# A change to a kernel

A Trainium2 kernel in Tile for eight cores. Each change is traced through the code before it is run; then its result is given, and at the end why.

## The inputs

From the reference program:

~~~python
kernel_name = 'mk_sandwich_d1_jaxref_r8_681cf9'
_drawn_inputs = setup_float32
def setup_float32(seed: int=0):
    np.random.seed(seed)
    _w = jnp.asarray
    def _L0_attn_setup():
        import jax, jax.numpy as jnp
        import numpy as np
        H = 16
        NB = 64
        NH = 6
        key = jax.random.key(0)
        k = jax.random.split(key, 6)
        E = 128
        B, S = (2, 256)
        return {'x': jax.random.normal(k[0], (B, S, E), jnp.float32), 'Wq': jax.random.normal(k[1], (E, E), jnp.float32) * E ** (-0.5), 'bq': jax.random.normal(k[2], (E,), jnp.float32) * 0.02, 'Wv': jax.random.normal(k[3], (E, E), jnp.float32) * E ** (-0.5), 'bv': jax.random.normal(k[4], (E,), jnp.float32) * 0.02, 'hyperplanes': jax.random.normal(k[5], (E // H + 1, NH), jnp.float32)}
    _L0_attn_in = _L0_attn_setup()
    def _L0_ffn_setup():
        import jax, jax.numpy as jnp
        import numpy as np
        D_IN, D_HID = (128, 512)
        def _ternary(key, shape):
            return jax.random.randint(key, shape, -1, 2).astype(jnp.float32)
        def _tlin(x, w, s):
            return jnp.einsum('bsi,oi->bso', x, w) * s
        key = jax.random.key(0)
        ks = jax.random.split(key, 12)
        inv = lambda fan: 1.0 / np.sqrt(fan).astype(np.float32)
        return {'x': jax.random.normal(ks[0], (4, 256, D_IN), dtype=jnp.float32), 'w1_w': _ternary(ks[1], (D_HID, D_IN)), 'w1_s': jax.random.uniform(ks[2], (D_HID,), dtype=jnp.float32) * inv(D_IN), 'w2_w': _ternary(ks[3], (D_HID, D_IN)), 'w2_s': jax.random.uniform(ks[4], (D_HID,), dtype=jnp.float32) * inv(D_IN), 'h1_w': _ternary(ks[5], (D_HID, D_HID)), 'h1_s': jax.random.uniform(ks[6], (D_HID,), dtype=jnp.float32) * inv(D_HID), 'h2_w': _ternary(ks[7], (D_HID, D_HID)), 'h2_s': jax.random.uniform(ks[8], (D_HID,), dtype=jnp.float32) * inv(D_HID), 'w3_w': _ternary(ks[9], (D_IN, D_HID)), 'w3_s': jax.random.uniform(ks[10], (D_IN,), dtype=jnp.float32) * inv(D_HID)}
    _L0_ffn_in = _L0_ffn_setup()
    _d = {'L0_attn_x': _L0_attn_in['x'], 'L0_attn_Wq': _L0_attn_in['Wq'], 'L0_attn_bq': _L0_attn_in['bq'], 'L0_attn_Wv': _L0_attn_in['Wv'], 'L0_attn_bv': _L0_attn_in['bv'], 'L0_attn_hyperplanes': _L0_attn_in['hyperplanes'], 'L0_ffn_w1_w': _L0_ffn_in['w1_w'], 'L0_ffn_w1_s': _L0_ffn_in['w1_s'], 'L0_ffn_w2_w': _L0_ffn_in['w2_w'], 'L0_ffn_w2_s': _L0_ffn_in['w2_s'], 'L0_ffn_h1_w': _L0_ffn_in['h1_w'], 'L0_ffn_h1_s': _L0_ffn_in['h1_s'], 'L0_ffn_h2_w': _L0_ffn_in['h2_w'], 'L0_ffn_h2_s': _L0_ffn_in['h2_s'], 'L0_ffn_w3_w': _L0_ffn_in['w3_w'], 'L0_ffn_w3_s': _L0_ffn_in['w3_s']}
    _x0 = _d['L0_attn_x']
    _d['L0_attn_x'] = jax.random.normal(jax.random.fold_in(jax.random.key(0), 1), (16, 512, 128), dtype=_x0.dtype)
    del _x0
    return _d
def setup_float32(seed=0):
    import zlib
    import numpy as np
    out = dict(_drawn_inputs(seed))
    spreads = {}
    factors = {'L0_attn_bv': 3.199}
    for name, (base, spread) in spreads.items():
        noise = np.random.default_rng([zlib.crc32(name.encode()), seed]).standard_normal(out[name].shape)
        drawn = base * np.exp(spread * noise) if base else spread * noise
        out[name] = jnp.asarray(drawn.astype(out[name].dtype))
    for name, factor in factors.items():
        out[name] = (out[name] * factor).astype(out[name].dtype)
    return out
def setup_inputs():
    return {k: jnp.asarray(v).astype(jnp.bfloat16) for k, v in setup_float32(0).items()}
~~~

## The kernel

This version passes the check below. Parts that the changes do not touch are left out, as marked.

~~~python
import math
from concourse import mybir
import concourse.bass as bass
ALU = mybir.AluOpType
AF = mybir.ActivationFunctionType
AX = mybir.AxisListType
BF = mybir.dt.bfloat16
F32 = mybir.dt.float32
NB_ = 2
NT = 4
NH = 16
EPS = 1e-5
REC_LO, REC_HI = 1e-31, 1e31
BETA = math.sqrt(62.0 / math.sqrt(128.0))
def input_shard_spec():
    return {"L0_attn_x": (("core_a", "core_b", "hbm"), None, None)}
def kernel(tc, ins, outs):
    nc = tc.nc
    x_in = ins["L0_attn_x"]
    out = outs[0]
    from contextlib import ExitStack
    with ExitStack() as st:
# ... lines 23 to 25 left out
        dp = st.enter_context(tc.tile_pool(name="dram", bufs=1, space=bass.MemoryType.DRAM))
        arm_on = []
        def psS(dt=F32):
            if arm_on:
                return psM(dt)
            return pp.tile([128, 512 if dt == F32 else 1024], dt, name="s", bufs=4)
        def psA(dt=F32):
            return pp.tile([128, 512 if dt == F32 else 1024], dt, name="a", bufs=4)
        cyc = [0]
        def psF(dt=F32):
            if arm_on:
                return psM(dt)
            cyc[0] = (cyc[0] + 1) % 7
            return psA(dt) if cyc[0] % 2 else psS(dt)
        def psM(dt=F32):
            return pp.tile([128, 512 if dt == F32 else 1024], dt, name="s", bufs=4)
        x_sb = cp.tile([128, NB_, NT, 128], BF, name="x_sb")
        wqv = cp.tile([128, 2, 128], BF, name="wqv")
# ... lines 44 to 46 left out
        hyp = cp.tile([9, 6], BF, name="hyp")
        bqc = cp.tile([128, 1], BF, name="bqc")
        bvB = cp.tile([128, 128], BF, name="bvB")
# ... lines 50 to 54 left out
        ident = cp.tile([128, 128], BF, name="ident")
# ... lines 56 to 60 left out
        ones = cp.tile([128, 128], BF, name="ones")
        nc.vector.memset(ones[:], 1.0)
        x_w = cp.tile([128, 512], BF, name="x_w")
        nc.vector.memset(x_w[:], 0.0)
        cst = cp.tile([128, 8], F32, name="cst")
        for col, val in ((0, EPS), (1, math.log(BETA)), (2, 0.0), (3, -0.5)):
            nc.vector.memset(cst[:, col:col + 1], val)
        cmat = cp.tile([128, 128], BF, name="cmat")
        SelL = cp.tile([128, 2, 4, 4, 32], BF, name="SelL")
        SelR = cp.tile([128, 2, 4, 4, 32], BF, name="SelR")
        selm = cp.tile([16, 4, 4, 32], BF, name="selm")
        w6 = cp.tile([128, 6], BF, name="w6")
        Vp = cp.tile([128, NB_ * 4, NT, 4, 32], BF, name="Vp")
        Vf = Vp[:].rearrange("p g t r k -> p (g t r) k")
        bm = cp.tile([128, 16], BF, name="bm")
        HB = cp.tile([128, 16, 6], BF, name="HB")
        pw = cp.tile([96, 16], BF, name="pw")
        thr = cp.tile([96, 1], F32, name="thr")
        bq = cp.tile([128, 1], F32, name="bq")
        lones = cp.tile([128, 1], F32, name="lones")
        mk8 = cp.tile([8, 4], BF, name="mk8")
        hmask = cp.tile([128, 1], F32, name="hmask")
        selbv = cp.tile([128, 8, 4, 9], BF, name="selbv")
        wh = cp.tile([128, 256], BF, name="wh")
        wl = cp.tile([128, 128], BF, name="wl")
        rep8 = cp.tile([8, 8, 16], BF, name="rep8")
        perm = cp.tile([128, 8, 16], BF, name="perm")
        hrep = cp.tile([9, 16, 6], BF, name="hrep")
        O = cp.tile([128, NB_ * NT, 128], F32, name="O")
        x1 = cp.tile([128, NB_ * NT, 128], F32, name="x1")
        rec_all = cp.tile([128, NB_ * 4, NT, 4], F32, name="rec_all")
        BB = cp.tile([128, NB_ * NH, 512], BF, name="BB")
        BT = cp.tile([128, NB_ * 4, NT, 4], F32, name="BT")
        flag = cp.tile([1, 1], mybir.dt.int32, name="flag")
        def fill_L(b):
            n = 3 if b == 0 else 4
            (nc.vector if b == 0 else nc.gpsimd).tensor_scalar(La[:, 4 * b + 4 - n:4 * b + 4].rearrange("p k f -> p (k f)"), x_w[:, 0:1].to_broadcast([128, 512 * n]), lones[:], 1.0, ALU.add, ALU.mult)
        def consts_0():
            for n in range(6):
                nc.vector.memset(w6[:, n:n + 1], float(2 ** n))
            nc.vector.memset(Ra[:, 1:3], 0.0)
            nc.vector.tensor_scalar(cmat[:], ident[:], -1.0 / 128.0, None, ALU.add)
            nc.vector.tensor_reduce(out=lones[:], in_=id4[:, :, 24:25], axis=AX.XY, op=ALU.add)
            fill_L(0)
            nc.vector.tensor_copy(perm[:], ident[:].rearrange("p (h d) -> p d h", d=8))
            nc.vector.tensor_copy(rep8[:], ident[0:8, 0:8].unsqueeze(2).to_broadcast([8, 8, 16]))
            nc.vector.tensor_tensor(mk8[:], ident[0:8, 0:4], ident[0:8, 4:8], ALU.add)
        def consts_1():
            with nc.allow_low_precision(reason="one nonzero term"):
                nc.vector.tensor_reduce(out=bm[:], in_=ident[:].rearrange("p (d h) -> p h d", d=8), axis=AX.X, op=ALU.add)
            nc.vector.memset(Ra[:, 3:4], 0.0)
            nc.vector.tensor_reduce(out=hmask[:], in_=id4[:, :, 0:8], axis=AX.XY, op=ALU.add)
            nc.vector.tensor_scalar(hmask[:], hmask[:], 1.0 / 62.0, None, ALU.mult)
        def consts_p():
            nc.gpsimd.memset(SelL[:], 0.0)
            pwt = cp.tile([96, 16, 6], BF, name="pwt")
# ... lines 117 to 130 left out
        def warm(n):
            ps = psM()
            for _ in range(n):
                nc.tensor.matmul(ps[:], lhsT=ones[:], rhs=x_w[:], start=True, stop=True)
        def consts_w():
# ... lines 136 to 138 left out
            wT = wp.tile([128, 256], BF, name="wT", bufs=1)
# ... lines 140 to 145 left out
            yield
            nc.vector.tensor_tensor(wl[:], ps[:, 0:128], wh[:, 0:128], ALU.subtract)
        def consts_bq():
            ps = psA()
            nc.tensor.matmul(ps[:, 8:9], lhsT=perm[:].rearrange("p d h -> p (d h)"), rhs=bqc[:], start=True, stop=True, skip_group_check=True)
            yield
            nc.vector.tensor_scalar(bq[:], ps[:, 8:9], BETA, None, ALU.mult)
            yield
        def consts_a():
            nc.vector.tensor_copy(hrep[:], hyp[:].unsqueeze(1).to_broadcast([9, 16, 6]))
            ps = psS()
            nc.tensor.matmul(ps[:, 0:6], lhsT=rep8[:].rearrange("p d h -> p (d h)"), rhs=hyp[0:8, :],
                             start=True, stop=True, skip_group_check=True)
            nc.tensor.matmul(ps[0:96, 6:7], lhsT=hrep[:].rearrange("p h n -> p (h n)"), rhs=ident[0:9, 8:9],
                             start=True, stop=True, skip_group_check=True)
            yield
            nc.vector.tensor_tensor(HB[:], bm[:].unsqueeze(2).to_broadcast([128, 16, 6]),
                                    ps[:, 0:6].unsqueeze(1).to_broadcast([128, 16, 6]), ALU.mult)
            nc.vector.tensor_scalar(thr[:], ps[0:96, 6:7], -BETA, None, ALU.mult)
            yield
        def consts_b():
            sb4 = selbv[:, 0:4, :, 0:8]
            nc.gpsimd.tensor_tensor(sb4, bvB[:].rearrange("p (g r d) -> p g r d", g=4, r=4),
                                    id4[:, :, 8:9].unsqueeze(1).to_broadcast([128, 4, 4, 8]), ALU.mult)
            nc.gpsimd.tensor_tensor(sb4, sb4, id4[:, :, 0:8].unsqueeze(1).to_broadcast([128, 4, 4, 8]), ALU.add)
            nc.gpsimd.tensor_copy(selbv[:, 0:4, :, 8], id4[:, :, 8].unsqueeze(1).to_broadcast([128, 4, 4]))
            nc.gpsimd.memset(Vf[:, 64:], 0.0)
            nc.gpsimd.memset(Vf[:, 64:, 8:9], 1.0)
        def layernorm_stats(src, nt, name, bias_col, use_pool=False):
            mv = wp.tile([128, nt, 2], F32, name=name + "mv")
            stt = wp.tile([128, nt, 6], F32, name=name + "st")
# ... lines 177 to 180 left out
            rs = wp.tile([128, nt], F32, name=name + "rs")
            if use_pool:
                ve = wp.tile([128, nt], F32, name=name + "ve")
                nc.gpsimd.tensor_scalar(ve[:], mv[:, :, 1], EPS, None, ALU.add)
                nc.gpsimd.tensor_tensor(rs[:], ve[:], cst[:, 3:4].to_broadcast([128, nt]), ALU.pow)
            else:
                ln = wp.tile([128, nt], F32, name=name + "ln")
                nc.scalar.activation(ln[:], mv[:, :, 1], AF.Ln, bias=cst[:, 0:1])
                nc.scalar.activation(rs[:], ln[:], AF.Exp, bias=cst[:, bias_col:bias_col + 1], scale=-0.5)
            return mv, rs
        st_b = [dict(L=[None] * 4, R=[None] * 4, H=[None] * 4) for _ in range(NB_)]
        bk_dram = [dp.tile([16, 512], BF, name="bkd%d" % b) for b in range(NB_)]
        La = cp.tile([128, 4 * NB_, 512], BF, name="La")
        Lt = [La[:, 4 * b:4 * b + 4] for b in range(NB_)]
        Ra = cp.tile([128, 4 * NB_, 512], BF, name="Ra")
        Rt = [Ra[:, 4 * b:4 * b + 4] for b in range(NB_)]
        Ha = cp.tile([128, 4 * NB_, 512], BF, name="Ha")
        Ht = [Ha[:, 4 * b:4 * b + 4] for b in range(NB_)]
        dM = [dp.tile([16, 512], BF, name="dM%d" % b) for b in range(NB_)]
        dL = [dp.tile([24, 16, 512], BF, name="dL%d" % b) for b in range(NB_)]
        dR = [dp.tile([24, 16, 512], BF, name="dR%d" % b) for b in range(NB_)]
        dH = [dp.tile([8, 16, 512], BF, name="dH%d" % b) for b in range(NB_)]
        def evac_L(b, g, ps):
            nc.scalar.activation(Lt[b][:, g], ps[:], AF.Identity, bias=lones[:])
            nc.gpsimd.tensor_scalar(Ht[b][:, g], Lt[b][:, g], hmask[:], None, ALU.mult)
        def st_rows(dst, lo, src):
            nc.sync.dma_start(out=dst[lo:lo + 8].rearrange("d h f -> (d h) f"), in_=src[:])
        def ld_rows(t, n, src, g0):
            for r in range(4):
                nc.sync.dma_start(out=t[32 * r:32 * r + n, g0:4], in_=src[:].rearrange("k (g r) f -> r k g f", r=4)[r, :, g0:4])
        def mm_R(b, g, ps):
            S = st_b[b]
            nc.tensor.matmul(ps[:], lhsT=SelR[:, 0, g].rearrange("p r k -> p (r k)"), rhs=S["HI"][:], start=True, stop=False)
            nc.tensor.matmul(ps[:], lhsT=SelR[:, 1, g].rearrange("p r k -> p (r k)"), rhs=S["LO"][:], start=False, stop=False)
        def end_R(b, g, ps):
            nc.tensor.matmul(ps[:], lhsT=selm[:, g].rearrange("p r k -> p (r k)"), rhs=st_b[b]["mrow"][:], start=False, stop=True)
            nc.scalar.copy(Rt[b][:, g], ps[:])
        def prep(b):
            S = st_b[b]
# ... lines 220 to 223 left out
            xT = wp.tile([128, 512], BF, name="xT")
# ... lines 225 to 230 left out
            rs8 = wp.tile([128, 8], BF, name="rs8")
            nc.vector.tensor_copy(rs8[:, 0:4], rs[:])
            nc.vector.tensor_tensor(rs8[:, 4:8], rs[:], rs8[:, 0:4], ALU.subtract)
            rt = psF(BF)
            nc.tensor.transpose(rt[0:8, 0:128], rs8[:], ident[:])
            nc.tensor.matmul(pr[:], lhsT=wl[:], rhs=xT[:], start=False, stop=True)
            prs = wp.tile([128, 512], F32, name="prs", bufs=1)
            nc.scalar.copy(prs[:], pr[:])
            yield
            zr = wp.tile([8, NT, 128], BF, name="zr")
# ... lines 241 to 245 left out
            Pf = wp.tile([128, 512], F32, name="Pf", bufs=1)
            nc.vector.tensor_tensor(Pf[:], prs[:], rb_ps[:], ALU.mult)
            HI = cp.tile([128, 512], BF, name="HI%d" % b)
            LO = cp.tile([128, 512], BF, name="LO%d" % b)
            S["HI"], S["LO"] = HI, LO
            nc.scalar.activation(HI[:], Pf[:], AF.Identity, bias=bq[:])
            yield
            pm = wp.tile([128, 2], F32, name="pm")
            nc.vector.tensor_reduce(out=pm[:, 0:1], in_=HI[:], axis=AX.X, op=ALU.max)
            nc.vector.tensor_reduce(out=pm[:, 1:2], in_=HI[:], axis=AX.X, op=ALU.min)
            c1 = wp.tile([128, 512], BF, name="c1", bufs=1)
            c2 = wp.tile([128, 512], BF, name="c2", bufs=1)
            nc.vector.tensor_scalar(c1[:], HI[:], pm[:, 0:1], None, ALU.mult)
            nc.vector.tensor_scalar(c2[:], HI[:], pm[:, 1:2], None, ALU.mult)
            nc.vector.tensor_tensor(c1[:], c1[:], c2[:], ALU.max)
            sq = wp.tile([128, 512], BF, name="sq", bufs=1)
            nc.gpsimd.tensor_tensor(sq[:], HI[:], HI[:], ALU.mult)
            hd = wp.tile([128, 512], BF, name="hd", bufs=1)
            nc.gpsimd.tensor_scalar(hd[:], HI[:], 1.0 / 62.0, 1.0, ALU.mult, ALU.mult)
            nc.gpsimd.memset(Ha[:, 1:], 0.0)
            bp = psA()
            nc.tensor.matmul(bp[0:96, :], lhsT=HB[:].rearrange("p h n -> p (h n)"), rhs=HI[:], start=True, stop=False)
            Lps = psA()
            nc.tensor.matmul(Lps[:], lhsT=SelL[:, 0, 0].rearrange("p r k -> p (r k)"), rhs=HI[:], start=True, stop=False)
            ct = psS(BF)
            es = psS()
            for i in range(NT):
                nc.tensor.transpose(ct[:, 128 * i:128 * i + 128], c1[:, 128 * i:128 * i + 128], ident[:])
            for i in range(NT):
                nc.tensor.matmul(es[:, 16 * i:16 * i + 16], lhsT=sq[:, 128 * i:128 * i + 128], rhs=bm[:], start=(i == 0), stop=(i == 3), skip_group_check=True)
            nc.vector.scalar_tensor_tensor(LO[:], Pf[:], bq[:], HI[:], ALU.add, ALU.subtract)
            nc.tensor.matmul(bp[0:96, :], lhsT=HB[:].rearrange("p h n -> p (h n)"), rhs=LO[:], start=False, stop=True)
            nc.tensor.matmul(Lps[:], lhsT=SelL[:, 1, 0].rearrange("p r k -> p (r k)"), rhs=LO[:], start=False, stop=True)
            Rps = psA()
            mm_R(b, 0, Rps)
            nc.scalar.activation(Lt[b][:, 0], Lps[:], AF.Identity, bias=lones[:])
            g0 = 1
            for k, t in ((0, HI), (8, HI), (16, LO)):
                st_rows(dL[b], k, t)
            for k, t in ((0, HI), (8, LO), (16, HI)):
                st_rows(dR[b], k, t)
            ld_rows(Lt[b], 24, dL[b], g0)
            st_rows(dH[b], 0, hd)
            ld_rows(Rt[b], 24, dR[b], g0)
            ld_rows(Ht[b], 8, dH[b], g0)
            yield
            em = wp.tile([128, NT * 16], F32, name="em")
            em3 = em[:].rearrange("p (t h) -> p t h", t=4)
            nc.vector.tensor_reduce(out=em3, in_=ct[:, 0:512].rearrange("p (t d h) -> p t h d", t=4, d=8), axis=AX.X, op=ALU.max)
            nc.vector.tensor_tensor(em[:], em[:], es[:, 0:64], ALU.max)
            mn = wp.tile([128, NT, 16], BF, name="mn")
            nc.vector.tensor_scalar(mn[:].rearrange("p t h -> p (t h)"), em[:], -63.0 / 62.0, -5.0, ALU.mult, ALU.add)
            set_mrow(b, lambda i: mn[:, i])
            bits = wp.tile([96, 512], BF, name="bits")
            nc.vector.tensor_scalar(bits[:], bp[0:96, :], thr[:], None, ALU.is_ge)
            nc.vector.tensor_scalar(Ht[b][:, 0], Lt[b][:, 0], hmask[:], None, ALU.mult)
            Bb = BB[:, NH * b:NH * b + NH]
            S["Bb"] = Bb
            def bcast(h, ps):
                nc.tensor.matmul(ps[:], lhsT=pw[:, h:h + 1].to_broadcast([96, 128]), rhs=bits[:], start=True, stop=True)
                nc.scalar.copy(Bb[:, h], ps[:])
            bcast(0, psS())
            bcast(1, psA())
            bt_ps = psS()
            for i in range(NT):
                nc.tensor.matmul(bt_ps[:, 16 * i:16 * i + 16], lhsT=bits[:, 128 * i:128 * i + 128], rhs=pw[:], start=(i == 0), stop=(i == 3), skip_group_check=True)
            nc.vector.tensor_copy(BT[:, 4 * b:4 * b + 4], bt_ps[:, 0:64].rearrange("p (t g r) -> p g t r", t=4, g=4))
            end_R(b, 0, Rps)
            yield
            bk = psA()
            nc.tensor.matmul(bk[0:16, :], lhsT=pw[:], rhs=bits[:], start=True, stop=True)
            for h in (2, 3):
                bcast(h, psA())
            bkr = wp.tile([16, 512], BF, name="bkr")
            nc.scalar.copy(bkr[:], bk[0:16, :])
            nc.sync.dma_start(out=bk_dram[b][:], in_=bkr[:])
            nc.sync.dma_start(out=dM[b][:], in_=S["mrow"][:])
            for g in (1, 2, 3):
                nc.sync.dma_start(out=Bb[:, 4 * g:4 * g + 4], in_=bk_dram[b][4 * g:4 * g + 4, :].partition_broadcast(128))
                if g == 1:
                    for r in range(4):
                        nc.sync.dma_start(out=Rt[b][32 * r + 24:32 * r + 25, g0:4], in_=dM[b][:].rearrange("(g r) f -> r g f", r=4)[r:r + 1, g0:4])
            yield
            vps = psF()
            for i in range(NT):
                nc.tensor.matmul(vps[:, 128 * i:128 * i + 128], lhsT=xT[:, 128 * i:128 * i + 128], rhs=wh[:, 128:256], start=(i == 0), stop=(i == 3), skip_group_check=True)
            rsv = wp.tile([128, NT], F32, name="rsv")
            nc.gpsimd.tensor_scalar(rsv[:], rs[:], 1.0 / BETA, 1.0, ALU.mult, ALU.mult)
            for i in range(NT):
                nc.scalar.activation(Vp[:, 4 * b:4 * b + 4, i, :, 0:8], vps[:, 128 * i:128 * i + 128].rearrange("p (g r d) -> p g r d", g=4, r=4), AF.Copy, scale=rsv[:, i:i + 1])
            yield
        def prep_fine(b):
            S = st_b[b]
            nc.gpsimd.memset(Ra[:, 4 * b:4 * b + 4], 0.0)
            fill_L(b)
            stt = wp.tile([128, NT, 6], F32, name="l1st")
            mv = wp.tile([128, NT, 2], F32, name="l1mv")
            ln = wp.tile([128, NT], F32, name="l1ln")
            rs = wp.tile([128, NT], F32, name="l1rs")
            tp = psF(BF)
            for i in range(NT):
                nc.tensor.transpose(tp[:, 128 * i:128 * i + 128], x_sb[:, b, i], ident[:])
            yield 1
            xT = wp.tile([128, 512], BF, name="xT")
            nc.scalar.copy(xT[:], tp[:, 0:512])
            for i in range(NT):
                nc.vector.bn_stats(stt[:, i], x_sb[:, b, i])
            yield 0
            for i in range(NT):
                nc.vector.bn_aggr(mv[:, i], stt[:, i])
            yield 0
            nc.scalar.activation(ln[:], mv[:, :, 1], AF.Ln, bias=cst[:, 0:1])
            nc.scalar.activation(rs[:], ln[:], AF.Exp, bias=cst[:, 1:2], scale=-0.5)
            yield 0
            rs8 = wp.tile([128, 8], BF, name="rs8")
            nc.vector.tensor_copy(rs8[:, 0:4], rs[:])
            nc.vector.tensor_tensor(rs8[:, 4:8], rs[:], rs8[:, 0:4], ALU.subtract)
            pr = psF()
            nc.tensor.matmul(pr[:], lhsT=wh[:, 0:128], rhs=xT[:], start=True, stop=False)
            nc.tensor.matmul(pr[:], lhsT=wl[:], rhs=xT[:], start=False, stop=True)
            prs = wp.tile([128, 512], F32, name="prs", bufs=1)
            nc.scalar.copy(prs[:], pr[:])
            yield 0
            rt = psF(BF)
            nc.tensor.transpose(rt[0:8, 0:128], rs8[:], ident[:])
            yield 1
            zr = wp.tile([8, NT, 128], BF, name="zr")
            nc.vector.tensor_tensor(zr[:], mk8[:].unsqueeze(2).to_broadcast([8, NT, 128]),
                                    rt[0:8, 0:128].unsqueeze(1).to_broadcast([8, NT, 128]), ALU.mult)
            yield 0
            rb_ps = psF()
            nc.tensor.matmul(rb_ps[:], lhsT=ones[0:8, :], rhs=zr[:].rearrange("p t e -> p (t e)"), start=True, stop=True)
            yield 1
            Pf = wp.tile([128, 512], F32, name="Pf", bufs=1)
            nc.vector.tensor_tensor(Pf[:], prs[:], rb_ps[:], ALU.mult)
            yield 0
            HI = cp.tile([128, 512], BF, name="HI%d" % b)
            LO = cp.tile([128, 512], BF, name="LO%d" % b)
            nc.scalar.activation(HI[:], Pf[:], AF.Identity, bias=bq[:])
            yield 0
            nc.vector.scalar_tensor_tensor(LO[:], Pf[:], bq[:], HI[:], ALU.add, ALU.subtract)
            hd = wp.tile([128, 512], BF, name="hd", bufs=1)
            nc.gpsimd.tensor_scalar(hd[:], HI[:], 1.0 / 62.0, 1.0, ALU.mult, ALU.mult)
            sq = wp.tile([128, 512], BF, name="sq", bufs=1)
            nc.gpsimd.tensor_tensor(sq[:], HI[:], HI[:], ALU.mult)
            yield 0
            for k, t in ((0, HI), (8, HI), (16, LO)):
                st_rows(dL[b], k, t)
            for k, t in ((0, HI), (8, LO), (16, HI)):
                st_rows(dR[b], k, t)
            ld_rows(Lt[b], 24, dL[b], 0)
            st_rows(dH[b], 0, hd)
            ld_rows(Rt[b], 24, dR[b], 0)
            ld_rows(Ht[b], 8, dH[b], 0)
            bp = psF()
            nc.tensor.matmul(bp[0:96, :], lhsT=HB[:].rearrange("p h n -> p (h n)"), rhs=HI[:], start=True, stop=False)
            nc.tensor.matmul(bp[0:96, :], lhsT=HB[:].rearrange("p h n -> p (h n)"), rhs=LO[:], start=False, stop=True)
            yield 1
            bits = wp.tile([96, 512], BF, name="bits")
            nc.vector.tensor_scalar(bits[:], bp[0:96, :], thr[:], None, ALU.is_ge)
            yield 0
            pm = wp.tile([128, 2], F32, name="pm")
            nc.vector.tensor_reduce(out=pm[:, 0:1], in_=HI[:], axis=AX.X, op=ALU.max)
            bk = psF()
            nc.tensor.matmul(bk[0:16, :], lhsT=pw[:], rhs=bits[:], start=True, stop=True)
            bkr = wp.tile([16, 512], BF, name="bkr")
            nc.scalar.copy(bkr[:], bk[0:16, :])
            nc.sync.dma_start(out=bk_dram[b][:], in_=bkr[:])
            S["Bb"] = Bb = BB[:, NH * b:NH * b + NH]
            for g in range(4):
                nc.sync.dma_start(out=Bb[:, 4 * g:4 * g + 4], in_=bk_dram[b][4 * g:4 * g + 4, :].partition_broadcast(128))
            yield 0
            nc.vector.tensor_reduce(out=pm[:, 1:2], in_=HI[:], axis=AX.X, op=ALU.min)
            bt_ps = psF()
            for i in range(NT):
                nc.tensor.matmul(bt_ps[:, 16 * i:16 * i + 16], lhsT=bits[:, 128 * i:128 * i + 128], rhs=pw[:], start=(i == 0), stop=(i == 3), skip_group_check=True)
            yield 1
            nc.vector.tensor_copy(BT[:, 4 * b:4 * b + 4], bt_ps[:, 0:64].rearrange("p (t g r) -> p g t r", t=4, g=4))
            c1 = wp.tile([128, 512], BF, name="c1", bufs=1)
            c2 = wp.tile([128, 512], BF, name="c2", bufs=1)
            nc.vector.tensor_scalar(c1[:], HI[:], pm[:, 0:1], None, ALU.mult)
            yield 0
            nc.vector.tensor_scalar(c2[:], HI[:], pm[:, 1:2], None, ALU.mult)
            nc.vector.tensor_tensor(c1[:], c1[:], c2[:], ALU.max)
            yield 0
            es = psF()
            ct = psF(BF)
            for i in range(NT):
                nc.tensor.transpose(ct[:, 128 * i:128 * i + 128], c1[:, 128 * i:128 * i + 128], ident[:])
            for i in range(NT):
                nc.tensor.matmul(es[:, 16 * i:16 * i + 16], lhsT=sq[:, 128 * i:128 * i + 128], rhs=bm[:], start=(i == 0), stop=(i == 3), skip_group_check=True)
            yield 1
            em = wp.tile([128, NT * 16], F32, name="em")
            em3 = em[:].rearrange("p (t h) -> p t h", t=4)
            nc.vector.tensor_reduce(out=em3, in_=ct[:, 0:512].rearrange("p (t d h) -> p t h d", t=4, d=8), axis=AX.X, op=ALU.max)
            nc.vector.tensor_tensor(em[:], em[:], es[:, 0:64], ALU.max)
            mn = wp.tile([128, NT, 16], BF, name="mn")
            nc.vector.tensor_scalar(mn[:].rearrange("p t h -> p (t h)"), em[:], -63.0 / 62.0, -5.0, ALU.mult, ALU.add)
            yield 0
            set_mrow(b, lambda i: mn[:, i])
            nc.sync.dma_start(out=dM[b][:], in_=S["mrow"][:])
            for r in range(4):
                nc.sync.dma_start(out=Rt[b][32 * r + 24:32 * r + 25, 0:4], in_=dM[b][:].rearrange("(g r) f -> r g f", r=4)[r:r + 1, 0:4])
            yield 0
            rsv = wp.tile([128, NT], F32, name="rsv")
            nc.gpsimd.tensor_scalar(rsv[:], rs[:], 1.0 / BETA, 1.0, ALU.mult, ALU.mult)
            for i2 in range(2):
                vps = psF()
                for i in (2 * i2, 2 * i2 + 1):
                    nc.tensor.matmul(vps[:, 128 * i:128 * i + 128], lhsT=xT[:, 128 * i:128 * i + 128], rhs=wh[:, 128:256], start=(i % 2 == 0), stop=(i % 2 == 1), skip_group_check=True)
                for i in (2 * i2, 2 * i2 + 1):
                    nc.scalar.activation(Vp[:, 4 * b:4 * b + 4, i, :, 0:8], vps[:, 128 * i:128 * i + 128].rearrange("p (g r d) -> p g r d", g=4, r=4), AF.Copy, scale=rsv[:, i:i + 1])
                yield 0
        def set_mrow(b, cols):
            mp = psS()
            for i in range(NT):
                nc.tensor.matmul(mp[0:16, 128 * i:128 * i + 128], lhsT=cols(i), rhs=ident[:], start=(i == 0), stop=(i == 3), skip_group_check=True)
            mrow = wp.tile([16, 512], BF, name="mrow")
            nc.scalar.copy(mrow[:], mp[0:16, :])
            st_b[b]["mrow"] = mrow
        OFF = (0, 512, 896, 1152)
        SYM = {(g, half): True for g in range(4) for half in range(2)}
        scur = {}
        mcur = {}
        Ecur = {}
        units = [(b, g, half, i) for b in range(NB_) for g in range(4) for i in range(NT) for half in range(2)]
        def do_s(u):
            if u >= len(units):
                return
            b, g, half, i = units[u]
            S = st_b[b]
            L = Lt[b][:, g]
            sym = SYM[g, half]
            c0 = 128 * i if sym else 0
            w = 512 - c0
            if sym and i == 0:
                for j in range(2):
                    mcur[b, g, half, j] = wp.tile([128, 1280], BF, name="M", bufs=6)
            sp = []
            for j in range(2):
                r = 2 * half + j
                rr = slice(32 * r, 32 * r + 32)
                ps = psS()
                nc.tensor.matmul(ps[:, 0:w], lhsT=L[rr, 128 * i:128 * i + 128], rhs=Ht[b][rr, g, c0:512], start=True, stop=True)
                sp.append(ps)
            for j in range(2):
                h = 4 * g + 2 * half + j
                dst = mcur[b, g, half, j][:, OFF[i]:OFF[i] + w] if sym else sp[j][:]
                nc.vector.scalar_tensor_tensor(dst, S["Bb"][:, h, c0:512], BT[:, 4 * b + g, i, h % 4:h % 4 + 1], sp[j][:, 0:w], ALU.is_equal, ALU.mult)
            scur[u] = sp
        def do_a(u):
            b, g, half, i = units[u]
            S = st_b[b]
            L, R = Lt[b][:, g], Rt[b][:, g]
            sym = SYM[g, half]
            A = [psA() for _ in range(2)] if sym else scur[u]
            for j in range(2):
                r = 2 * half + j
                rr = slice(32 * r, 32 * r + 32)
                nc.tensor.matmul(A[j][:], lhsT=L[rr, 128 * i:128 * i + 128], rhs=R[rr, :], start=sym, stop=not sym, skip_group_check=True)
            if sym:
                for j in range(2):
                    M = mcur[b, g, half, j]
                    for k in range(i):
                        o = OFF[k] + 128 * (i - k)
                        nc.tensor.matmul(A[j][:, 128 * k:128 * k + 128], lhsT=M[:, o:o + 128], rhs=ident[:], start=False, stop=False, skip_group_check=True)
                    nc.tensor.matmul(A[j][:, 128 * i:512], lhsT=ident[:], rhs=M[:, OFF[i]:OFF[i] + 512 - 128 * i], start=False, stop=True, skip_group_check=True)
            for j in range(2):
                E = wp.tile([128, 512], BF, name="E", bufs=22)
                nc.scalar.activation(E[:], A[j][:], AF.Exp)
                Ecur[b, g, i, 2 * half + j] = E
        otc = {}
        def av_part(b, g, i):
            if i == 0:
                otc[b, g] = psM()
            OT = otc[b, g]
            for r in range(4):
                nc.tensor.matmul(OT[32 * r:32 * r + 32, :], lhsT=Vp[:, 4 * b + g, i, r, :], rhs=Ecur[b, g, i, r][:],
                                 start=(i == 0), stop=(i == NT - 1), skip_group_check=True)
        def av_end(b, g):
            OTs = wp.tile([128, 512], BF, name="OTs")
            if b == 1 and g == 3:
                nc.vector.tensor_copy(OTs[:], otc[b, g][:])
            else:
                nc.scalar.copy(OTs[:], otc[b, g][:])
            yield
            ot = psM()
            otv = ot[:].rearrange("p (t r k) -> p t r k", t=4, r=4)
            for i in range(NT):
                nc.tensor.matmul(otv[:, i, :, 0:9], lhsT=OTs[:, 128 * i:128 * i + 128], rhs=selbv[:, g], start=(i == 0), stop=(i == 3), skip_group_check=True)
            Og = O[:, NT * b:NT * b + NT, 32 * g:32 * g + 32].rearrange("p t (r d) -> p t r d", d=8)
            rec = rec_all[:, 4 * b + g]
            if b == 1 and g == 3:
                nc.vector.reciprocal(rec, otv[:, :, :, 8])
                nc.vector.tensor_tensor(Og, otv[:, :, :, 0:8], rec.unsqueeze(3).to_broadcast([128, NT, 4, 8]), ALU.mult)
            else:
                ots = wp.tile([128, NT, 4, 8], F32, name="ots")
                nc.vector.reciprocal(rec, otv[:, :, :, 8])
                nc.scalar.copy(ots[:], otv[:, :, :, 0:8])
                nc.gpsimd.tensor_tensor(Og, ots[:], rec.unsqueeze(3).to_broadcast([128, NT, 4, 8]), ALU.mult)
            yield
        xn2T = cp.tile([128, NB_, 512], BF, name="xn2T")
        def post_attn(b, bg=False):
            eng = nc.gpsimd if bg else nc.vector
            sl = slice(NT * b, NT * b + NT)
            def stats(src, name):
                stt = wp.tile([128, NT, 6], F32, name=name + "st")
                mv = wp.tile([128, NT, 2], F32, name=name + "mv")
                for i in range(NT):
                    nc.vector.bn_stats(stt[:, i], src[:, NT * b + i])
                    if i % 2 == 1:
                        yield
                for i in range(NT):
                    nc.vector.bn_aggr(mv[:, i], stt[:, i])
                yield
                rs = wp.tile([128, NT], F32, name=name + "rs")
                ve = wp.tile([128, NT], F32, name=name + "ve")
                nc.gpsimd.tensor_scalar(ve[:], mv[:, :, 1], EPS, None, ALU.add)
                nc.gpsimd.tensor_tensor(rs[:], ve[:], cst[:, 3:4].to_broadcast([128, NT]), ALU.pow)
                yield
                yield
                res[name] = (mv, rs)
            res = {}
            yield from stats(O, "l2")
            mv, rs = res["l2"]
            t = wp.tile([128, NT, 128], F32, name="lt", bufs=1)
            for i in range(NT):
                eng.tensor_scalar(t[:, i], O[:, NT * b + i], mv[:, i, 0:1], rs[:, i:i + 1], ALU.subtract, ALU.mult)
            eng.tensor_tensor(x1[:, sl], t[:], x_sb[:, b], ALU.add)
            for _ in range(4 if bg else 0):
                yield
            yield from stats(x1, "l3")
            mv, rs = res["l3"]
            xn = wp.tile([128, NT, 128], BF, name="xn2")
            for i in range(NT):
                eng.tensor_scalar(xn[:, i], x1[:, NT * b + i], mv[:, i, 0:1], rs[:, i:i + 1], ALU.subtract, ALU.mult)
            for _ in range(4 if bg else 0):
                yield
# ... lines 584 to 591 left out
        def post_halves(b):
            t = wp.tile([128, NT, 128], F32, name="lt", bufs=1)
            xn = wp.tile([128, NT, 128], BF, name="xn2")
            tp = psS(BF)
            def stats(src, hf, name):
                stt = wp.tile([128, 2, 6], F32, name=name + "hst")
                mv = wp.tile([128, 2, 2], F32, name=name + "hmv")
                rs = wp.tile([128, 2], F32, name=name + "hrs")
                ve = wp.tile([128, 2], F32, name=name + "hve")
                for j in range(2):
                    nc.vector.bn_stats(stt[:, j], src[:, NT * b + 2 * hf + j])
                for j in range(2):
                    nc.vector.bn_aggr(mv[:, j], stt[:, j])
                nc.gpsimd.tensor_scalar(ve[:], mv[:, :, 1], EPS, None, ALU.add)
                nc.gpsimd.tensor_tensor(rs[:], ve[:], cst[:, 3:4].to_broadcast([128, 2]), ALU.pow)
                return mv, rs
            def norm(dst, src, st, hf):
                mv, rs = st
                for j in range(2):
                    i = 2 * hf + j
                    nc.vector.tensor_scalar(dst[:, i], src[:, NT * b + i], mv[:, j, 0:1], rs[:, j:j + 1], ALU.subtract, ALU.mult)
            sO = [stats(O, hf, "l2") for hf in range(2)]
            yield
            sX = []
            for hf in range(2):
                norm(t, O, sO[hf], hf)
                sl = slice(2 * hf, 2 * hf + 2)
                sx = slice(NT * b + 2 * hf, NT * b + 2 * hf + 2)
                nc.vector.tensor_tensor(x1[:, sx], t[:, sl], x_sb[:, b, sl], ALU.add)
                sX.append(stats(x1, hf, "l3"))
                yield
# ... lines 623 to 629 left out
        w1T = cp.tile([128, 4, 128], BF, name="w1T")
        w2T = cp.tile([128, 4, 128], BF, name="w2T")
        h1T = cp.tile([128, 4, 512], BF, name="h1T")
        h2T = cp.tile([128, 4, 512], BF, name="h2T")
        w3T = cp.tile([128, 4, 128], BF, name="w3T")
        def prep_weights():
# ... lines 636 to 639 left out
            def tr(srcs, dst):
                tp = psS(BF)
                for j, src in enumerate(srcs):
                    nc.tensor.transpose(tp[:, 128 * j:128 * j + 128], src, ident[:])
                nc.scalar.copy(dst, tp[:, 0:512])
# ... lines 645 to 653 left out
            yield
        gT, h1o, h2o = [None] * 2, [None] * 2, [None] * 2
        def ff():
            return cp.tile([128, 4, 512], BF, name="ff", bufs=4)
        yo = cp.tile([128, NB_ * NT, 128], BF, name="yo")
        def ffn_a_mm(b, m, ps=psF):
            if gT[b] is None:
                gT[b] = ff()
            p1 = ps()
            nc.tensor.matmul(p1[:], lhsT=w1T[:, m], rhs=xn2T[:, b], start=True, stop=True)
            s = wp.tile([128, 512], BF, name="E", bufs=22)
            nc.scalar.activation(s[:], p1[:], AF.Silu, scale=sc[:, m:m + 1])
            p2 = ps()
            nc.tensor.matmul(p2[:], lhsT=w2T[:, m], rhs=xn2T[:, b], start=True, stop=True)
            return lambda: nc.vector.scalar_tensor_tensor(gT[b][:, m], p2[:], sc[:, 4 + m:5 + m], s[:], ALU.mult, ALU.mult)
        def ffn_a_m(b, m):
            ffn_a_mm(b, m)()
        def ffn_h(src, wT, dst, sbase, b, cols=slice(0, 512)):
            if dst[b] is None:
                dst[b] = ff()
            for m in range(4):
                ps = psF()
                n = cols.stop - cols.start
                for k in range(4):
                    nc.tensor.matmul(ps[:, 0:n], lhsT=wT[:, k, 128 * m:128 * m + 128], rhs=src[b][:, k, cols], start=(k == 0), stop=(k == 3))
                nc.scalar.activation(dst[b][:, m, cols], ps[:, 0:n], AF.Gelu, scale=sc[:, sbase + m:sbase + m + 1])
                yield
        def ffn_h1(b):
            h1o[b] = ff()
            ps = [psF() for _ in range(4)]
            for k in range(2):
                for m in range(4):
                    nc.tensor.matmul(ps[m][:], lhsT=h1T[:, k, 128 * m:128 * m + 128], rhs=gT[b][:, k], start=(k == 0), stop=False)
            for m in range(4):
                for k in (2, 3):
                    nc.tensor.matmul(ps[m][:], lhsT=h1T[:, k, 128 * m:128 * m + 128], rhs=gT[b][:, k], start=False, stop=(k == 3))
                nc.scalar.activation(h1o[b][:, m], ps[m][:], AF.Gelu, scale=sc[:, 8 + m:9 + m])
                yield
        def ffn_out(b, t0=0, n=NT, use_pool=True):
# ... lines 693 to 702 left out
            t = wp.tile([128, NT, 128], F32, name="lt4", bufs=1)
            for j in range(n):
                nc.vector.tensor_scalar(t[:, j], ps[:, 128 * j:128 * j + 128], mv[:, j, 0:1], rs[:, j:j + 1], ALU.subtract, ALU.mult)
            sl = slice(NT * b + t0, NT * b + t0 + n)
            nc.vector.tensor_tensor(yo[:, sl], t[:, 0:n], x1[:, sl], ALU.add)
            yield
        def drain(gen):
            for _ in gen:
                pass
        sc_b = cp.tile([128, 17], BF, name="sc_b")
        sc = cp.tile([128, 17], F32, name="sc")
        sh = cp.tile([128, 4], F32, name="sh")
        s12 = cp.tile([128, 4], F32, name="s12")
        w1n = cp.tile([128, 4, 128], BF, name="w1n")
        w2n = cp.tile([128, 4, 128], BF, name="w2n")
        h1n = cp.tile([128, 4, 512], BF, name="h1n")
        h2n = cp.tile([128, 4, 512], BF, name="h2n")
        w3n = cp.tile([128, 512], BF, name="w3n")
        def load_weights():
            nc.sync.dma_start(out=w1n[:], in_=ins["L0_ffn_w1_w"][:, :].rearrange("(m p) i -> p m i", p=128))
            nc.sync.dma_start(out=w2n[:], in_=ins["L0_ffn_w2_w"][:, :].rearrange("(m p) i -> p m i", p=128))
            nc.sync.dma_start(out=h1n[:], in_=ins["L0_ffn_h1_w"][:, :].rearrange("(m p) i -> p m i", p=128))
            nc.sync.dma_start(out=h2n[:], in_=ins["L0_ffn_h2_w"][:, :].rearrange("(m p) i -> p m i", p=128))
            nc.sync.dma_start(out=w3n[:], in_=ins["L0_ffn_w3_w"][:, :])
            for k, n in enumerate(("w1_s", "w2_s", "h1_s", "h2_s")):
                nc.sync.dma_start(out=sc_b[:, 4 * k:4 * k + 4], in_=ins["L0_ffn_" + n][:].rearrange("(m p) -> p m", p=128))
            nc.sync.dma_start(out=sc_b[:, 16:17], in_=ins["L0_ffn_w3_s"][:].unsqueeze(1))
        ET = mybir.EngineType
        cntb = cp.tile([128, 1], BF, name="cntb")
        def check_den_dve():
            ra = rec_all[:].rearrange("p g t r -> p (g t r)")
            ok = wp.tile([128, 128], F32, name="ok", bufs=1)
            cnt = wp.tile([128, 1], F32, name="cnt", bufs=1)
            nc.vector.scalar_tensor_tensor(ok[:], ra, REC_HI, ra, ALU.is_le, ALU.mult)
            nc.vector.tensor_scalar(ok[:], ok[:], REC_LO, None, ALU.is_ge)
            nc.vector.tensor_reduce(out=cnt[:], in_=ok[:], axis=AX.X, op=ALU.add)
            nc.vector.tensor_copy(cntb[:], cnt[:])
        def check_den_pe():
            ps = psS()
            nc.tensor.matmul(ps[0:1, 0:1], lhsT=cntb[:], rhs=ones[:, 0:1], start=True, stop=True)
            nc.vector.tensor_scalar(flag[:], ps[0:1, 0:1], 16383.5, None, ALU.is_lt)
        def exact_rerun():
            def scores(k, ki, r):
                rr = slice(32 * r, 32 * r + 32)
                lt = Tc[0][rr, :]
                ps = psS()
                nc.tensor.matmul(ps[:], lhsT=lt, rhs=Tc[1][rr, :], start=True, stop=True)
                nc.vector.scalar_tensor_tensor(ps[:], B3[:, k, r].rearrange("p o f -> p (o f)"), BTf[:, ki, r:r + 1].rearrange("p o f -> p (o f)"), ps[:], ALU.is_equal, ALU.mult)
                nc.tensor.matmul(ps[:], lhsT=lt, rhs=Tc[2][rr, :], start=False, stop=True, skip_group_check=True)
                return ps
            def stage(k):
                for j, t in ((1, Ha), (2, Ra)):
                    Tc[j] = wp.tile([128, 512], BF, name=("hd", "c1", "c2")[j], bufs=1)
                    nc.gpsimd.tensor_copy(Tc[j][:], t[:, k].rearrange("p o f -> p (o f)"))
            def stage_i(ki):
                Tc[0] = wp.tile([128, 512], BF, name="hd", bufs=1)[:, 0:128]
                nc.gpsimd.tensor_copy(Tc[0], La[:].rearrange("p k (i f) -> p (k i) f", f=128)[:, ki].rearrange("p o f -> p (o f)"))
            Tc = [None] * 3
            arm_on.append(1)
            BTf = BT[:].rearrange("p k i r -> p (k i) r")
            B3 = BB[:].rearrange("p (k r) f -> p k r f", r=4)
            keep = wp.tile([128, 1], F32, name="keep", bufs=1)
            mx = wp.tile([128, 8, NT, 4], F32, name="mx", bufs=1)
            mxf = mx[:].rearrange("p k i r -> p (k i) r")
            mn = wp.tile([128, NT, 16], BF, name="mnx", bufs=1)
            Of = wp.tile([128, 8, NT, 4, 8], F32, name="Of", bufs=1)
            nc.vector.tensor_scalar(keep[:], lones[:], -1.0, 1.0, ALU.mult, ALU.add)
            nc.vector.tensor_scalar(Ra[:], Ra[:], keep[:], None, ALU.mult)
            nc.gpsimd.tensor_copy(selbv[:, 4:8], selbv[:, 0:4])
            with tc.For_i(0, 32, 1, hint_engines=()) as v:
# ... lines 773 to 776 left out
                for r in range(4):
                    nc.vector.tensor_reduce(out=mxf[:, ki, r:r + 1].rearrange("p o f -> p (o f)"), in_=scores(k, ki, r)[:], axis=AX.X, op=ALU.max)
            with tc.For_i(0, NB_, 1, hint_engines=()) as bv:
                nc.vector.tensor_scalar(mn[:].rearrange("p i (g r) -> p g i r", g=4), mx[:, bass.ds(bv * 4, 4)], -1.0, None, ALU.mult)
                set_mrow(0, lambda i: mn[:, i])
                with tc.For_i(0, 4, 1, hint_engines=()) as gv:
# ... lines 783 to 786 left out
                    nc.tensor.matmul(ps[:], lhsT=selm[:, bass.ds(gv, 1)].rearrange("p o r k -> p (o r k)"), rhs=st_b[0]["mrow"][:], start=True, stop=True)
                    nc.vector.tensor_tensor(Tc[2][:], Tc[2][:], ps[:], ALU.add)
                    acc = wp.tile([128, 512], F32, name="Pf", bufs=1)
                    nc.vector.memset(acc[:], 0.0)
                    with tc.For_i(0, NT, 1, hint_engines=()) as iv:
                        ki = bass.ds(kv * 4 + iv, 1)
                        stage_i(ki)
                        Vc = wp.tile([128, 4, 32], BF, name="Vc", bufs=1)
                        nc.gpsimd.tensor_copy(Vc[:], Vp[:].rearrange("p k i r c -> p (k i) r c")[:, ki].rearrange("p o r c -> p (o r) c"))
                        Es = []
                        for r in range(4):
                            ps = scores(k, ki, r)
                            Es.append(wp.tile([128, 512], BF, name="E", bufs=22))
                            nc.scalar.activation(Es[r][:], ps[:], AF.Exp)
                        OT = psM()
                        for r in range(4):
                            nc.tensor.matmul(OT[32 * r:32 * r + 32, :], lhsT=Vc[:, r, :], rhs=Es[r][:], start=True, stop=True, skip_group_check=True)
                        nc.vector.tensor_tensor(acc[:], acc[:], OT[:], ALU.add)
                    OTs = wp.tile([128, 512], BF, name="OTs")
                    nc.scalar.copy(OTs[:], acc[:])
# ... lines 807 to 811 left out
                    rec = wp.tile([128, NT, 4], F32, name="rec", bufs=1)
# ... lines 813 to 829 left out
        with tc.manual_schedule(engines={ET.PE, ET.DVE, ET.Activation, ET.Pool, ET.SP}):
# ... lines 831 to 848 left out
            with nc.allow_low_precision(reason="one nonzero term"):
                nc.vector.tensor_reduce(out=pw[:], in_=pwt[:], axis=AX.X, op=ALU.add)
            next(ca)
            next(p0)
# ... lines 853 to 864 left out
            def misc():
                while fifo:
                    try:
                        next(fifo[0])
                        return
                    except StopIteration:
                        fifo.pop(0)
# ... lines 872 to 898 left out
            def fill(n):
                ps = psS()
                for _ in range(n):
                    nc.tensor.matmul(ps[:], lhsT=ones[:], rhs=x_w[:], start=True, stop=True)
# ... lines 903 to 987 left out
~~~

## The check

Each version is built for the chip and then run in the instruction-level simulator with its race detector on. The run must end, and the outputs must be finite and agree with the reference within bounds. A version can fail by a data race, a semaphore race, a deadlock, NaN or inf, wrong values, a read of memory that it has not written, or a refusal by the build. The simulator fills memory that was never written with NaN and refuses most reads of bytes that still belong to an earlier tile. Tile gives a tile its slot at its first write; tiles of one tag take their slots in the order in which the code first writes them, while other ready work may be reordered; a deadlock over slots is found when the kernel is built. The race detector takes semaphore waits and drains, with what follows from them, as order. Queue order serves between TensorE's matmuls and transposes, except in the row-tile case below; on another engine it does not order a compute instruction's write after an earlier compute instruction's read, whatever the distance. It also counts as data races, when nothing orders them, two engines on one PSUM bank and 32-partition quadrant, reads included; two matmuls from different row tiles of one tiling mode into one bank and quadrant; and two Pool instructions in which different Q7 cores both read or both write the same 16 partitions, the cores being counted from each operand's start partition. A wait on an engine's compute instruction covers its earlier compute instructions. Most reads of SBUF or PSUM bytes last written under another tensor's name are refused, padding included.

## Change 1, to the kernel above

~~~diff
--- before.py
+++ after.py
@@ -383,7 +383,9 @@
             LO = cp.tile([128, 512], BF, name="LO%d" % b)
             nc.scalar.activation(HI[:], Pf[:], AF.Identity, bias=bq[:])
             yield 0
-            nc.vector.scalar_tensor_tensor(LO[:], Pf[:], bq[:], HI[:], ALU.add, ALU.subtract)
+            nc.gpsimd.tensor_scalar(Pf[:], Pf[:], bq[:], 1.0, ALU.add, ALU.mult)
+            nc.gpsimd.tensor_tensor(LO[:], Pf[:], HI[:], ALU.subtract)
+            yield 0
             hd = wp.tile([128, 512], BF, name="hd", bufs=1)
             nc.gpsimd.tensor_scalar(hd[:], HI[:], 1.0 / 62.0, 1.0, ALU.mult, ALU.mult)
             sq = wp.tile([128, 512], BF, name="sq", bufs=1)
@@ -423,10 +425,11 @@
             nc.vector.tensor_copy(BT[:, 4 * b:4 * b + 4], bt_ps[:, 0:64].rearrange("p (t g r) -> p g t r", t=4, g=4))
             c1 = wp.tile([128, 512], BF, name="c1", bufs=1)
             c2 = wp.tile([128, 512], BF, name="c2", bufs=1)
-            nc.vector.tensor_scalar(c1[:], HI[:], pm[:, 0:1], None, ALU.mult)
-            yield 0
-            nc.vector.tensor_scalar(c2[:], HI[:], pm[:, 1:2], None, ALU.mult)
-            nc.vector.tensor_tensor(c1[:], c1[:], c2[:], ALU.max)
+            nc.gpsimd.tensor_scalar(c1[:], HI[:], pm[:, 0:1], 1.0, ALU.mult, ALU.mult)
+            yield 0
+            nc.gpsimd.tensor_scalar(c2[:], HI[:], pm[:, 1:2], 1.0, ALU.mult, ALU.mult)
+            yield 0
+            nc.gpsimd.tensor_tensor(c1[:], c1[:], c2[:], ALU.max)
             yield 0
             es = psF()
             ct = psF(BF)
~~~

### Trace

1. Hunks.
   - Hunk 1 is in `prep_fine(b)`. The DVE `scalar_tensor_tensor` into `LO` becomes two Pool instructions: an in-place `Pf = (Pf + bq) * 1.0`, then `LO = Pf - HI`. A `yield 0` follows. Buffers: `Pf` (F32, tag "Pf", bufs=1), `HI` and `LO` (BF, cp), `bq` [128,1] F32.
   - Hunk 2 moves the `c1` and `c2` products and the max from DVE to Pool, with `1.0, ALU.mult` as second operation, and adds a `yield 0` before the max. Buffers: `c1`, `c2` (BF, bufs=1), `HI`, `pm` [128,2] F32.
   - No PSUM tile, pool tag, shape or DMA is added.

2. Operand legality of hunk 1. `Pf`, `HI`, `LO` and `bq` are all SBUF. The Trainium skill's PSUM page bars GpSimd from PSUM; the PSUM operand `rb_ps` stays in `nc.vector.tensor_tensor(Pf[:], prs[:], rb_ps[:], ALU.mult)`. A pointer scalar on Pool already appears in `evac_L` and, with `eng = nc.gpsimd`, in `post_attn`. The new F32-minus-BF input mix is not spelled out by the skill for Pool; ordinary elementwise there computes in fp32, and nothing printed makes it illegal.

3. Does the in-place write of `Pf` damage `HI`? `nc.scalar.activation(HI[:], Pf[:], AF.Identity, bias=bq[:])` reads `Pf` on ScalarE, and the Pool write comes next in program order without reading `HI`. Were nothing to order them, this would be a race and a double `bq`. `Pf` is a Tile tile accessed by name, so the write-after-read on Activation is tracked and a wait is put on the Pool instruction. `manual_schedule` fixes issue order; the printed code carries no hand-written semaphores, so waits still come from tracking. `HI` reads the old `Pf`.

4. Values of `LO`. Before: `(Pf + bq) - HI`, fp32 inside. After: `Pf + bq` rounded to F32 in `Pf`, times 1.0, minus `HI`, rounded to BF. The F32 tile keeps the low part; equal up to an fp32 rounding. Does anything read `Pf` afterwards expecting the old value? In `prep_fine` nothing does; `exact_rerun` takes a fresh tile under that tag, `acc`, and memsets it.

5. Pool after Pool. The `LO` subtraction reads `Pf` written by the instruction in front. Both start at partition 0 over 128 partitions, so core k reads only what core k wrote; the cross-core staleness warned of for consecutive Pool instructions does not arise, and the tracked read-after-write serves too. The next Pool instructions, `hd` and `sq`, only read `HI` and write other tiles.

6. Readers of `LO`: `st_rows(dL[b], 16, LO)`, `st_rows(dR[b], 8, LO)` and the second `bp` matmul. All follow in program order and name the tile, so they wait on Pool instead of DVE. `LO` has no other writer for this b.

7. Hunk 2 by hand. `pm[:, 0:1]` is written by DVE a step after `bits`; `pm[:, 1:2]` after the `yield 0` following `bk`. Both precede the Pool products. The `* 1.0` changes nothing, and the max is the same op on BF values. `c1` feeds four `nc.tensor.transpose(ct...)` after the next yield, now waiting on Pool. The earlier tile under "c1", from `prep(0)`, is released by its PE transposes; under "c2", by the DVE max. Those accesses precede in order, so the bufs=1 slots can free.

8. Could waits form a circle? Pool waits for DVE (`pm`) and Activation (`HI`) instructions issued before it; PE waits for Pool issued before it. Any other Pool work ahead in the queue, such as `Og` in `av_end`, depends on still earlier instructions. No backward edge appears.

9. Do two more yields break PSUM slots? Neither new yield has a PSUM tile of this generator outstanding: at the first, `rb_ps` was read by DVE earlier; at the second, `bt_ps` was already copied to `BT`. `es` and `ct` are still allocated together before a `yield 1`, as the diff leaves them. What moves is which attention unit lies beside each later step, and perhaps the shared `cyc` order if another `psF` caller interleaves.

10. Does batch 1 still finish before use? `do_s` needs `S["Bb"]` and `Lt[1]`; `do_a` needs the `mrow` rows in `Rt[1]`. The driver loops in lines 872 to 898 are left out, so whether steps are counted or drained cannot be seen. A fixed count two steps short would break the last `Vp` or `mrow` steps; no printed line shows one.

11. Weighing. Riskiest new access: Pool's in-place write of `Pf` behind ScalarE's read, closed by tracking on the `activation(HI[:], Pf[:], ...)` access. The residual risk is the unseen driver and the extra steps. Forecast: it passes.

Verdict before the run: it passes the check (chance of passing: 82 in 100).

### Result

The version was refused by the build.

~~~text
AssertionError: tensor_tensor on nc.gpsimd: max with in0 dt.bfloat16, in1 dt.bfloat16 and out dt.bfloat16 has no Pool-engine datapath: with a floating-point out the Pool engine runs only pow, or add, subtract and mult on floating-point inputs (neuron-cc: NCC_IBIR766 "the Pool engine only supports pow/add/subtract/mult for float TensorTensor", or NCC_IXCG966 / NCC_IXCG083 when in0 is a 32- or 64-bit integer); use nc.vector.tensor_tensor
~~~

## Trying a fix

The message refuses a `tensor_tensor` on `nc.gpsimd` whose operation is `max` and whose two inputs and output are all bfloat16: with a floating-point output, Pool runs only pow, add, subtract and mult. Among the printed lines one instruction fits, `nc.gpsimd.tensor_tensor(c1[:], c1[:], c2[:], ALU.max)` in `prep_fine`, because `c1` and `c2` are BF tiles. The second hunk set it off by moving the max from DVE; step 7 checked the values of that max but not whether Pool has it. The other new Pool operations are add, mult and subtract, and the printed Pool `tensor_tensor` calls elsewhere use mult, add, subtract or pow. A repair that keeps this `tensor_tensor` max needs an engine that runs it on floating-point tiles. `prep(0)` runs this same max on `nc.vector`, so only this line returns there; both products, the `LO` pair and the added yields stay.

~~~diff
--- before.py
+++ after.py
@@ -430,5 +430,5 @@
             nc.gpsimd.tensor_scalar(c2[:], HI[:], pm[:, 1:2], 1.0, ALU.mult, ALU.mult)
             yield 0
-            nc.gpsimd.tensor_tensor(c1[:], c1[:], c2[:], ALU.max)
+            nc.vector.tensor_tensor(c1[:], c1[:], c2[:], ALU.max)
             yield 0
             es = psF()
~~~

DVE already runs this max on the same kind of tiles, so the refusal goes. Tile tracks `c1` and `c2`, so DVE waits for both Pool products and the PE transposes wait for DVE. No tile, slot or shape changes. Two risks remain: the left-out driver may count steps of `prep_fine`, which has two more yields, and a fault behind the build refusal may show. The printed code names neither, so a pass is likelier. Chance of passing: 80 in 100.

The patched version passed the check.

The run confirms that the build takes the other new Pool lines and that the patched version passes in the simulator; it was not run on a chip. The patch cures the fault and gives up only the max on Pool. No other printed line needs mending. The cause's "calls elsewhere use mult, add, subtract or pow" is wrong on subtract: the one printed Pool `tensor_tensor` that subtracts is the new `LO` line.

## Why change 1 failed

The refusal rests on the message's list of what Pool's `tensor_tensor` runs with a floating-point output; max is outside it, and the assertion stops the build before any program exists. Before the change the line was on `nc.vector`, where the list does not apply. The Trainium skill's GPSIMD page steers elementwise add, mul and max to VectorE, but on grounds of speed.

The trace in hindsight. Step 7 went wrong: "the max is the same op on BF values" checks the arithmetic and not whether Pool has the operation. Step 2 tested legality for hunk 1 only and settled it with "nothing printed makes it illegal", closing on the absence of a rule; no step asked the question for the new Pool max.

The printed code held a hint, not a proof. Before the change, every printed `nc.gpsimd.tensor_tensor` uses `ALU.mult`, `ALU.add` or `ALU.pow`, and `post_attn` through `eng` adds only another `ALU.add`. The printed elementwise maxima, such as `nc.vector.tensor_tensor(em[:], em[:], es[:, 0:64], ALU.max)`, are on DVE; that one reads PSUM, which Pool cannot, but the `c1` line read only SBUF.

A Pool operation with no precedent in the kernel should have stayed an open risk in step 11, which instead named the in-place `Pf` write and the unseen driver. The patched version keeps that write and the added yields, and passes.

To carry over. When an elementwise `tensor_tensor` moves to Pool, check its ALU operation against what that engine supports for the dtypes, operand by operand: with a floating-point output, pow is accepted, as are add, subtract and mult on floating-point inputs, and any other operation, max included, is refused at build.
